# A change to a kernel

A Trainium2 kernel in raw Bass. Each change is traced through the code before it is run; then its result is given, and at the end why.

## The inputs

From the reference program:

~~~python
kernel_name = 'mk_flamingo_gated_d1_seqx_r2_3cc987'
~~~

The reference program's inputs, by name, type and shape:

~~~text
x: float32 [8, 512, 1024]
ctx_2048: float32 [8, 512, 1024]
g_xattn: float32 [1]
g_ffn: float32 [1]
L0_xattn_time_decay: float32 [1024]
L0_xattn_time_first: float32 [1024]
L0_ffn_w1: float32 [4096, 1024]
L0_ffn_b1: float32 [4096]
L0_ffn_w2: float32 [1024, 4096]
L0_ffn_b2: float32 [1024]
~~~

## The kernel

This version passes the check below. Parts that the changes do not touch are left out, as marked.

~~~python
import concourse.bass as bass
from concourse import mybir
from contextlib import ExitStack
F32 = mybir.dt.float32
BF16 = mybir.dt.bfloat16
F16 = mybir.dt.float16
ALU = mybir.AluOpType
ACT = mybir.ActivationFunctionType
AX = mybir.AxisListType.X
RMAX = bass.bass_isa.ReduceOp.max
class Chain:
    def __init__(self, eng, sem):
        self.eng, self.sem, self.base, self.n = eng, sem, 0, 0
# ... lines 14 to 23 left out
class Lagged(Chain):
    def slot(self):
        ge(self.eng, self.sem, self.base + self.n - 1)
# ... lines 27 to 32 left out
def ge(eng, sem, value):
    if not isinstance(value, int) or value > 0:
        eng.wait_ge(sem, value)
def flamingo_wkv_ffn(nc, x, ctx, g_xattn, g_ffn, time_decay, time_first, w1, b1, w2, b2, out):
    NB, T, D = x.shape
    I = w1.shape[0]
    P = 128
    NT = T // P
    NC = D // P
    NI = I // P
    HALF = D // 2
    CH = NC // 2
    NTB = NB
    G0 = 4
    NQ = NI // G0
    GT = 1024
    NG = NB * T // GT
    TB2 = 256
    NB2 = NB * T // TB2
    QMAX, QEPS, LNEPS = 127.0, 1e-8, 1e-5
    MAGIC = 12582912.0
# ... lines 54 to 60 stand in the diff
        def sb(name, shape, dt):
            return es.enter_context(nc.sbuf_tensor(name, shape, dt))
        def sem(name):
            return es.enter_context(nc.semaphore(name))
        XS = NT * D
        A_W = 16384
        E_W = A_W + NB * XS
        arena = sb("arena", [P, E_W + 3072], F32)
        def words(at, n):
            return arena[:, at:at + n]
# ... lines 71 to 77 left out
        def xqT(tb):
            return arena[:, bass.ds(tb * 2048, 2048)].bitcast(BF16).rearrange("p (c s) -> p c s", c=NC)
        KH = NI // 2
# ... lines 81 to 85 left out
        X = [A_W + b * XS for b in range(NB)]
        ROWS = words(X[6] + 2048, P)
        W2T = words(X[0], 4 * XS).bitcast(F16).rearrange("p (i h) -> p i h", i=NI)
        B11, B12, B21, B22 = (W2T[:, a * KH:(a + 1) * KH, b * 512:(b + 1) * 512] for a in range(2) for b in range(2))
        TF1, TF2, TF4 = (words(i * 4096, 4096).bitcast(F16).rearrange("p (i h) -> p i h", i=KH) for i in range(3))
        TF3 = B12
        HA1 = [form(12288, 2), form(X[5], 2)]
        HA2 = [form(14336, 2), form(X[5] + 2048, 2)]
        HS1 = [form(X[4], 1), form(X[4] + 3072, 1)]
# ... lines 95 to 107 stand in the diff
        HST = [words(X[7] + i * GT, GT) for i in range(4)]
        X2B = [words(X[7] + i * D, D) for i in range(2)]
        def h_ramp(tb):
            return arena[:, bass.ds(A_W - 2048 + tb * XS, 2048)].rearrange("p (i s) -> p i s", i=G0)
        w1T0 = words(E_W, 2048).bitcast(BF16).rearrange("p (g c i) -> p g c i", g=G0, c=NC)
# ... lines 113 to 119 stand in the diff
        bns = sb("bns", [P, NT, 12], F32)
        bnm = sb("bnm", [P, NT, 2], F32)
        NTT = NB * NT
        nm2, ss2, mx2, rs2, tq2, qs, qo = (sb(n, [P, NTT], F32) for n in
                                           ("nm2", "ss2", "mx2", "rs2", "tq2", "qs", "qo"))
        cols = sb("cols", [P, 2 * NC + NI], F32)
        td, tf_, b1c = cols[:, 0:NC], cols[:, NC:2 * NC], cols[:, 2 * NC:2 * NC + NI]
        am1, sw1, iw1, sc1 = (sb(n, [P, 2 * G0], F32) for n in ("am1", "sw1", "iw1", "sc1"))
        am2, sw2 = (sb(n, [P, NC], F32) for n in ("am2", "sw2"))
        dec, eu, lsc, lbi = (sb(n, [P, NC], F32) for n in ("dec", "eu", "lsc", "lbi"))
        one = sb("one", [P, 24], F32)
        g2, tg = one[:, 0:2], one[:, 2:4]
        eps_c, magic_c = one[:, 4:5], one[:, 5:6]
        amr, ams, y0, y1, y2c, isx, sx = (one[:, i:i + 1] for i in range(6, 13))
        hmr, hms, sh, ish, tsh, iw2 = (one[:, i:i + 1] for i in range(13, 19))
        psum = es.enter_context(nc.psum_tensor("psum", [P, 8, 512], F32))
        def bank(k):
            return psum[:, k, :]
# ... lines 138 to 158 left out
        xn_ready, qb_ready, xq_T, xq_ready = (sem(n) for n in ("xn_ready", "qb_ready", "xq_T", "xq_ready"))
        mm1, gelu, h_max = sem("mm1"), sem("gelu"), sem("h_max")
        h_st = [sem(f"h_st{i}") for i in range(4)]
        w1_ld = [sem(f"w1_ld{i}") for i in range(2)]
        w1_inv, w1_b = sem("w1_inv"), sem("w1_b")
        w1_tr = [sem(f"w1_tr{i}") for i in range(2)]
# ... lines 165 to 176 stand in the diff
        x2b_ok, o_ready = sem("x2b_ok"), sem("o_ready")
        o_st = [sem(f"o_st{i}") for i in range(2)]
        dve_own, act_own = sem("dve_own"), sem("act_own")
# ... lines 180 to 182 left out
        RAMP_GELU = G0 * NTB
        LAST = NB - 1
        EKV_DVE = (2, 3)
        X2_SUM, X2_SQUARE = (2, 3, 4, 5), (3, 4, 5, 6)
        AHEAD = 2 * NT
        H_ORDER = (0, 4, 1, 5, 2, 6, 3, 7)
# ... lines 189 to 194 stand in the diff
            return HF0[q8 - 4] if isinstance(B, int) and B == 0 and q8 >= 4 else HF[q8 % 4]
        def h_part_ld(B, q8):
            if isinstance(B, int) and B == 0:
                return (hf0_ld if q8 >= 4 else hf_ld)[q8 % 4], 16
            return hf_ld[q8 % 4], 16 * (2 * B + q8 // 4)
        with nc.Block() as block:
            @block.sync
            def _(sp):
# ... lines 203 to 205 left out
                def load_v(b, par):
                    for hf in range(2):
                        sp.dma_start(V[2 * par + hf], batch_view(ctx, b)[:, :, hf * HALF:(hf + 1) * HALF]
                                     ).then_inc(v_ld[2 * par + hf], 16)
# ... lines 210 to 220 left out
                sp.dma_start(ROWS[2 * NC:2 * NC + NI, :], b1.rearrange("(i p) -> i p", p=P)).then_inc(const_ld, 16)
# ... lines 222 to 239 left out
                for i in range(G0):
                    sp.dma_start(W1F0[i], w1[i * P:(i + 1) * P, :]).then_inc(w1a_ld, 16)
                store_x2(6, x2_st)
                store_x2(7, x2_st7)
                def store_ramp(tb, k):
                    sp.wait_ge(gelu, G0 * (tb + 1))
                    for i in range(G0):
                        sp.dma_start(h_dram[bass.ds(2 * tb, 2), :, i, :].rearrange("t p s -> p t s"),
                                     h_ramp(tb)[:, i, :].rearrange("p (t s) -> p t s", t=2)
                                     ).then_inc(h_st[k], 16)
                def transpose_w1(m, slot, par):
                    sp.wait_ge(w1_b, m + 1)
                    ge(sp, mm1, RAMP_GELU + NG * (m - 3))
                    sp.sem_inc(sp_steps, 1)
                    sp.dma_start_transpose(W1S[slot], W1B[par]).then_inc(w1_tr[par], 16)
                def transpose_w2(u, r, k):
                    sp.wait_ge(w2_b, u + 1)
# ... lines 257 to 281 stand in the diff
                                 HST[slot].rearrange("p (t s) -> p t s", t=4)).then_inc(h_st[slot], 16)
# ... lines 283 to 293 stand in the diff
                        if not first and tg == 1:
                            transpose_w2(G0 * q + jj, q, jj)
                        if first and tg == 2 and jj == 1:
                            load_w2(1)
                        if tg == 2 and jj == 3:
                            load_w2(q + 1)
                def load_h_part(B, q8):
                    k = H_ORDER[q8]
                    done = h_part_ld(B, q8)[0]
                    sp.dma_start(h_part(B, q8), h_dram[bass.ds(B, 1), :, 4 * k:4 * k + 4, :].rearrange("o p i s -> p (o i) s")
# ... lines 304 to 331 stand in the diff
                        for s in w2_tr:
                            sp.wait_ge(s, 16 * 2 * NC)
                        load_h_part(0, 3)
                        sp.wait_ge(w2_b, 4 * NC)
                        for q8 in range(4, 7):
                            load_h_part(0, q8)
# ... lines 338 to 354 stand in the diff
                def load_x2(B, tt):
                    if not isinstance(B, int) or B > 0:
                        sp.wait_ge(o_st[tt], 16 * B)
                    sp.dma_start(X2B[tt], x2_rows(x2_dram, B)[tt * P:(tt + 1) * P, :]).then_inc(x2b_ld[tt], 16)
                def store_o(B, tt):
# ... lines 360 to 365 stand in the diff
                def block_dma(B, first, last):
                    for tt in range(2):
                        if not first:
                            store_o(B - 1, tt)
# ... lines 370 to 392 left out
                for tt in range(2):
                    sp.wait_ge(o_st[tt], 16 * NB2)
            @block.gpsimd
            def _(pool):
                nc.gpsimd.memset(ROWS, 0.0).then_inc(rows_zero, 1)
                nc.gpsimd.memset(identf[:, :], 0.0).then_inc(ident_f, 1)
# ... lines 399 to 402 left out
                nc.gpsimd.tensor_copy(identb[:, :], identf[:, :]).then_inc(ident_ok, 1)
                own = Chain(pool, pool_own)
                def round_weights(dst, src, inv, done):
                    own(nc.gpsimd.tensor_scalar(src, src, inv, MAGIC, ALU.mult, ALU.add))
                    pool.sem_inc(pool_steps, 1)
                    nc.gpsimd.tensor_scalar(dst, src, 1.0, -MAGIC, ALU.mult, ALU.add).then_inc(done, 1)
# ... lines 409 to 411 left out
                def x_coefs(b, par):
# ... lines 413 to 422 left out
                    nc.gpsimd.tensor_scalar(kb[:, c], kb[:, c], 1.0, -SHIFT, ALU.mult, ALU.add).then_inc(x_coef, 1)
                POOL_LINKS = 6
                def ekv(b, gen, par, hf, tiles):
                    pool.wait_ge(v_ld[2 * par + hf], 16 * gen)
                    for t in tiles:
                        pool.wait_ge(ek_ready, NC * b + NT * hf + t + 1)
                        v = V[2 * par + hf][:, t, :]
                        nc.gpsimd.tensor_tensor(v, v, EK[hf][:, t, :], ALU.mult).then_inc(ekv_ready, 1)
                def divide(n, s):
                    pool.wait_ge(recip, n + 1)
                    nd = ND[s % 2]
                    nc.gpsimd.tensor_tensor(nd[:, 0, :], nd[:, 0, :], nd[:, 1, :], ALU.mult).then_inc(y_ready, 1)
# ... lines 435 to 459 left out
                def round_w1(m, slot, k, done):
                    pool.wait_ge(w1_inv, m + 1)
                    ge(pool, w1_tr[slot], 16 * done)
                    pool.sem_inc(pool_steps, 1)
                    round_weights(W1B[slot], W1F[slot], iw1[:, G0 + k:G0 + k + 1], w1_b)
                def round_w2(u, r, slot, k, done):
# ... lines 466 to 478 stand in the diff
                    else:
                        round_w2(G0 * q + jj, q, jj % 2, jj, 2 * q + jj // 2)
                for jj in range(G0):
                    turn_pool(1, jj)
                with pool.Fori(2, NQ - 1) as q:
                    own.enter(2 * G0, q - 2)
# ... lines 485 to 501 stand in the diff
                pool.wait_ge(brow_ok, 1)
                with pool.Fori(0, NB2) as B:
                    for tt in range(2):
                        add_bias(B, tt)
            @block.scalar
            def _(act):
                own = Chain(act, act_own)
                stat = Lagged(act, act_stat)
                def apart():
                    act.sem_inc(act_steps, 1)
# ... lines 512 to 525 left out
                def x_rsqrt(b, par):
# ... lines 527 to 531 left out
                    nc.scalar.activation(rstd[:, c], lv[:, c], ACT.Exp, scale=-0.5).then_inc(x_r0, 1)
                def exp_k(b, par, hf, tiles):
# ... lines 534 to 536 left out
                    for t in tiles:
                        c = NT * par + t
                        nc.scalar.activation(EK[hf][:, t, :], x_at(b)[:, t, hf * HALF:(hf + 1) * HALF], ACT.Exp,
                                             scale=rstd[:, c:c + 1], bias=kb[:, c:c + 1]).then_inc(ek_ready, 1)
# ... lines 541 to 547 left out
                def x2_square(b, t):
# ... lines 549 to 552 left out
                    nc.scalar.activation(SQ, x_at(b)[:, t, :].rearrange("p (a s) -> p a s", a=2), ACT.Square,
                                         bias=nm2[:, bass.ds(NT * b + t, 1)],
# ... lines 555 to 614 left out
                nc.scalar.activation(rs2[:, :], rs2[:, :], ACT.Exp, scale=-0.5).then_inc(r2_ready, 1)
                act.wait_ge(amr_ready, 2)
                own(nc.scalar.activation(y0, ams, ACT.Ln))
                nc.scalar.activation(y0, y0, ACT.Exp, scale=-0.5).then_inc(ylog_ready, 1)
# ... lines 619 to 622 left out
                def ramp_gelu(tb, i):
                    act.wait_ge(mm1, G0 * tb + i + 1)
                    apart()
                    nc.scalar.activation(h_ramp(tb)[:, i, :], bank(i), ACT.Gelu, scale=sc1[:, i:i + 1],
                                         bias=b1c[:, i:i + 1]).then_inc(gelu, 1)
# ... lines 628 to 636 left out
                        normalise(NT * tb + i + AHEAD)
                for tb in (NTB - 2, NTB - 1):
                    for i in range(G0):
# ... lines 640 to 645 stand in the diff
                    act.wait_ge(h_max, RAMP_GELU + g - 3)
                    apart()
                    nc.scalar.activation(HST[slot].rearrange("p (a s) -> p a s", a=2),
                                         psum[:, 2 * (slot % 2):2 * (slot % 2) + 2, :], ACT.Gelu,
                                         scale=sc1[:, G0 + jj:G0 + jj + 1], bias=b1c[:, bass.ds(j, 1)]).then_inc(gelu, 1)
                with act.Fori(1, NQ - 1) as q:
                    for jj in range(G0):
# ... lines 653 to 660 stand in the diff
                        nc.scalar.activation(h_part(B, q8), h_part(B, q8), ACT.Identity, scale=ish, bias=magic_c
                                             ).then_inc(hn_ready, 1)
                def seed(B):
                    act.wait_ge(mm2, 7 * B + 1)
# ... lines 665 to 675 stand in the diff
                    if more:
                        scale_h(B + 1, (0, 1))
                    seed(B)
# ... lines 679 to 681 left out
                    if more:
                        scale_h(B + 1, (4, 5))
                    copy_u2(B)
# ... lines 685 to 691 stand in the diff
                block_act(NB2 - 1, False)
            @block.vector
            def _(dve):
# ... lines 695 to 756 left out
                def prep_w1a(i):
                    dve.wait_ge(w1a_ld, 16 * G0)
                    own(nc.vector.tensor_reduce(am1[:, i:i + 1], W1F0[i], axis=AX, op=ALU.max,
                                                apply_absolute_value=True))
# ... lines 761 to 815 left out
                for t in range(NT):
                    dve.wait_ge(x2_sq, NT * LAST + t + 1)
                    nc.vector.tensor_reduce(mx2[:, NT * LAST + t:NT * LAST + t + 1], SQ_LAST[t % 2],
                                            axis=mybir.AxisListType.XY, op=ALU.max).then_inc(x2_max, 1)
# ... lines 820 to 824 left out
                nc.vector.tensor_reduce(amr, qo[:, :], axis=AX, op=ALU.max).then_inc(am_ready, 1)
# ... lines 826 to 834 left out
                nc.vector.tensor_tensor(qo[:, :], nm2[:, :], qs[:, :], ALU.mult).then_inc(q_coef, 1)
                own(nc.vector.tensor_tensor(y2c, y0, ams, ALU.mult))
                own(nc.vector.tensor_scalar(sx, y2c, 1.0 / QMAX, None, ALU.mult))
                nc.vector.tensor_scalar(sc1[:, 0:G0], sw1[:, 0:G0], sx, None, ALU.mult).then_inc(q_coef, 1)
                evict_w1a(1)
                def round_x(k, t):
# ... lines 841 to 843 left out
                    nc.vector.tensor_scalar(qb[:, t % 2, :], tb_x, MAGIC, -MAGIC, ALU.add, ALU.add).then_inc(qb_ready, 1)
                def evict_x(tb, t):
                    dve.wait_ge(xq_T, NT * tb + t + 1)
                    nc.vector.tensor_copy(xqT(tb)[:, :, t * P:(t + 1) * P], bank_t(4 + t)).then_inc(xq_ready, 1)
                def ramp_max(tb, i):
                    c = G0 * tb + i
                    dve.wait_ge(gelu, c + 1)
                    nc.vector.tensor_reduce(hmax[:, bass.ds(c, 1)], h_ramp(tb)[:, i, :], axis=AX, op=ALU.max,
                                            apply_absolute_value=True).then_inc(h_max, 1)
                def prep_w1(m, slot, k, gen):
                    col = G0 + k
                    dve.wait_ge(w1_ld[slot], 16 * gen)
                    own(nc.vector.tensor_reduce(am1[:, col:col + 1], W1F[slot], axis=AX, op=ALU.max,
                                                apply_absolute_value=True))
                    own(w_scales(am1[:, col:col + 1], sw1[:, col:col + 1], iw1[:, col:col + 1]))
                    nc.vector.tensor_scalar(sc1[:, col:col + 1], sw1[:, col:col + 1], sx, None, ALU.mult).then_inc(w1_inv, 1)
                def ramp(tb, more):
# ... lines 861 to 863 left out
                    evict_x(tb + 1, 1)
                    round_x(k + 3, 3)
                    ramp_max(tb, 0)
# ... lines 867 to 878 stand in the diff
                round_x(0, 0)
                round_x(1, 1)
                evict_w1a(2)
# ... lines 882 to 892 left out
                dve.wait_ge(h_st[0], 2 * 16 * G0)
                ramp(NTB - 2, False)
                W1_LINKS = 3
# ... lines 896 to 902 stand in the diff
                ramp_max(NTB - 1, 0)
                ramp_max(NTB - 1, 1)
                ramp_max(NTB - 1, 2)
                ramp_max(NTB - 1, 3)
                def group_max(g, slot):
                    dve.wait_ge(gelu, RAMP_GELU + g + 1)
# ... lines 909 to 915 stand in the diff
                            prep_w2(jj // 2)
                        if tg_ == 0 and not isinstance(q, int) and jj == 0:
                            prep_w2(q)
# ... lines 919 to 923 left out
                with dve.Fori(2, NQ - 1) as q:
                    own.enter(G0 * W1_LINKS + W2_LINKS, q - 2)
                    for jj in range(G0):
# ... lines 927 to 936 stand in the diff
                    if n == 3:
                        dve.wait_ge(brow_ld, 16)
                        nc.vector.tensor_scalar(BROW, BROW, tg[:, 1:2], None, ALU.mult).then_inc(brow_ok, 1)
# ... lines 940 to 955 left out
                    if n == 13:
                        dve.wait_ge(w2f_ready, 12)
                        w2_form(TF4, B21, TF2, 0)
# ... lines 959 to 965 stand in the diff
                nc.vector.reciprocal(ish, sh).then_inc(h_coef, 1)
                dve.wait_ge(h_coef, 1)
                own(nc.vector.tensor_tensor(tsh, sh, tg[:, 1:2], ALU.mult))
                def round_h(B, q8, par):
                    k = H_ORDER[q8]
# ... lines 971 to 977 stand in the diff
                                            ).then_inc(hq_ready, 1)
                def form_s13(B, par, half):
                    c = slice(8 * half, 8 * half + 8)
                    dve.wait_ge(hq_ready, 8 * B + 4 * half + 4)
                    nc.vector.tensor_tensor(HS1[par][:, c, :], HA1[par][:, 1, c, :], HA2[par][:, 1, c, :], ALU.add
                                            ).then_inc(hs_ready, 1)
                    dve.wait_ge(hs_ready, 8 * B + 4 * half + 1)
# ... lines 985 to 990 left out
                def form_s4(B, par, half):
                    c = slice(8 * half, 8 * half + 8)
                    dve.wait_ge(hs_ready, 8 * B + 4 * half + 3)
# ... lines 994 to 997 left out
                def to_out(B, k, tt, h):
                    own.sync()
                    dve.wait_ge(x2b_ok, 2 * B + tt + 1)
                    o = X2B[tt][:, h * 512:(h + 1) * 512]
                    nc.vector.tensor_tensor(o, bank(k), o, ALU.add).then_inc(o_ready, 1)
                BLOCK_LINKS = 5
                def block_dve(B, par, first, more):
                    nx = 1 - par
                    if not first:
                        dve.wait_ge(mm2, 7 * B)
# ... lines 1008 to 1012 left out
                    if more:
                        for q8 in (1, 2, 3):
                            round_h(B + 1, q8, nx)
                        form_s13(B + 1, nx, 0)
# ... lines 1017 to 1023 stand in the diff
                    to_out(B, 0, 0, 0)
                    dve.wait_ge(mm2, 7 * B + 5)
                    dve.wait_ge(e5_ok, B + 1)
                    nc.vector.tensor_tensor(bank(3), bank(2), E5, ALU.add).then_inc(c22_ok, 1)
# ... lines 1028 to 1036 left out
                    dve.wait_ge(mm2, 7 * B + 6)
# ... lines 1038 to 1042 left out
                    by_scale(1, 1)
                    if more:
                        form_s4(B + 1, nx, 1)
# ... lines 1046 to 1055 stand in the diff
                    for half in range(2):
                        nc.vector.tensor_tensor(HS2[0][:, c[half], :], HS1[0][:, c[half], :], HA1[0][:, 0, c[half], :],
                                                ALU.subtract).then_inc(hs_ready, 1)
                    for half in range(2):
                        nc.vector.tensor_tensor(HA1[0][:, 1, c[half], :], HA1[0][:, 0, c[half], :],
                                                HA1[0][:, 1, c[half], :], ALU.subtract).then_inc(hs_ready, 1)
                    dve.wait_ge(hs_ready, 4)
                    for half in range(2):
# ... lines 1064 to 1070 stand in the diff
                    dve.wait_ge(s_, 2 * 16 * G0 + 16 * (NI - G0))
                block_dve(0, 0, True, True)
                with dve.Fori(0, (NB2 - 2) // 2) as it:
# ... lines 1074 to 1078 left out
                dve.wait_ge(mm2, 7 * NB2)
# ... lines 1080 to 1082 left out
            def _(pe):
                def transposes(dst, src, n, ident):
                    for i in range(n):
                        last = nc.tensor.transpose(dst(i), src(i), ident)
# ... lines 1087 to 1089 left out
                transposes(lambda i: bank(3)[:, 0:P], lambda i: ROWS, 1, identf[:, :]).then_inc(rows_T, 1)
                def kv_transpose(b, par, c):
                    n, hf, cc = NC * b + c, c // CH, c % CH
                    if cc == 0:
                        pe.wait_ge(ekv_ready, NC * b + NT * (hf + 1) - len(EKV_DVE))
                    ge(pe, nd_ready, n - 1)
                    for a, src in enumerate((V[2 * par + hf], EK[hf])):
                        last = transposes(lambda t: bank(2 * (c % 2) + a)[:, t * P:(t + 1) * P],
                                          lambda t: src[:, t, cc * P:(cc + 1) * P], NT, identf[:, :])
                    last.then_inc(kv_T, 1)
                def y_transpose(n, s):
                    pe.wait_ge(y_ready, n + 1)
                    ge(pe, x2_ready, n - 1)
                    transposes(lambda t: bank(4 + s % 2)[:, t * P:(t + 1) * P],
                               lambda t: ND[s % 2][:, 0, t * P:(t + 1) * P], NT, identf[:, :]).then_inc(y_T, 1)
# ... lines 1105 to 1125 left out
                def xq_transpose(k, t):
                    pe.wait_ge(qb_ready, k + 1)
# ... lines 1128 to 1130 left out
                def ramp_product(tb, i):
                    ge(pe, gelu, G0 * (tb - 1) + i + 1)
                    for c in range(NC):
                        last = nc.tensor.matmul(bank(i), w1T0[:, i, c, :], xqT(tb)[:, c, :],
                                                start=(c == 0), stop=(c == NC - 1))
                    last.then_inc(mm1, 1)
# ... lines 1137 to 1151 left out
                def group_product(q, jj, tg_, g, slot):
                    pe.wait_ge(w1_tr[jj % 2], 16 * (2 * (q - 1) + jj // 2 + 1))
                    pe.wait_ge(gelu, RAMP_GELU + g - 1)
                    for c in range(NC):
                        for h in range(2):
# ... lines 1157 to 1168 stand in the diff
                                                stop=(i == KH - 1), skip_group_check=onto)
                    last.then_inc(mm2, 1)
                def block_product(B, par):
# ... lines 1172 to 1183 stand in the diff
                        pe.wait_ge(w2f_ready, 4)
                    product(1, HS1[par], TF1, False)
                    pe.wait_ge(seed_ok, B + 1)
                    pe.wait_ge(hs_ready, 4 if first else 8 * B + 7)
# ... lines 1188 to 1195 stand in the diff
                    product(2, s3, TF3, True)
                    pe.wait_ge(e5_ok, B + 1)
                    pe.wait_ge(hs_ready, 8 * B + 8)
                    product(1, HS4[par], B22, True)
# ... lines 1200 to 1228 left out
~~~

## The check

Each version is built for the chip and then run in the instruction-level simulator with its race detector on. The run must end, and the outputs must be finite and agree with the reference within bounds. A version can fail by a data race, a semaphore race, a deadlock, NaN or inf, wrong values, a read of memory that it has not written, or a refusal by the build. The simulator fills memory that was never written with NaN and refuses most reads of bytes that still belong to an earlier tile.

## Change 1, to the kernel above

~~~diff
--- before.py
+++ after.py
@@ -54,7 +54,6 @@
     SHIFT, UCAP = 40.0, 87.0
     h_dram = nc.dram_tensor("h_spill", (NB2, P, NI, TB2), F32).ap()
     x2_dram = nc.dram_tensor("x2_spill", (NB, T, D), F32).ap()
-    sw2_dram = nc.dram_tensor("sw2_row", (NC, P), F32).ap()
     def batch_view(t, b):
         return t[bass.ds(b, 1)].rearrange("o (t p) c -> p (o t) c", p=P)
     with ExitStack() as es:
@@ -95,13 +94,14 @@
         HS2 = [form(X[4] + 1024, 1), form(X[7] + 2048, 1)]
         HS4 = [form(X[4] + 2048, 1), form(X[7] + 3072, 1)]
         W1F = [words(X[4] + i * D, D) for i in range(2)]
-        W1B = [words(X[4] + 2048 + i * 512, 512).bitcast(BF16) for i in range(2)]
+        W1B = [words(X[5] + i * 512, 512).bitcast(BF16) for i in range(2)]
         W1S = [words(a, 512).bitcast(BF16).rearrange("p (c i) -> p c i", c=NC)
-               for a in (X[4] + 3072, X[4] + 3584, X[6], X[6] + 512)]
-        W2F = words(X[5], I)
+               for a in (X[5] + 1024, X[5] + 1536, X[6], X[6] + 512)]
+        W2F = arena[:, X[4] + 2048:X[4] + 2048 + 2 * XS].rearrange("p (a s) -> p a s", a=2)[:, :, 0:2048]
         HF = [words(a, 1024).rearrange("p (i s) -> p i s", i=4) for a in (E_W, E_W + 1024, E_W + 2048, X[6] + 1024)]
         U2, E5 = words(X[6], 512), words(X[6] + 512, 512)
-        HF0 = [words(X[5] + i * 1024, 1024).rearrange("p (i s) -> p i s", i=4) for i in range(4)]
+        HF0 = [words(a, 1024).rearrange("p (i s) -> p i s", i=4)
+               for a in (X[4] + 2048, X[4] + 3072, X[5] + 2048, X[5] + 3072)]
         W2B = [words(X[6] + 1024 + i * 512, 512).bitcast(F16) for i in range(2)]
         SROW = words(X[6] + 2048, D)
         BROW = words(X[6] + 3072, D)
@@ -113,7 +113,7 @@
         qb = words(E_W + 2048, 1024).bitcast(BF16).rearrange("p (a c) -> p a c", a=2)
         identf = sb("identf", [P, P], F32)
         identb = sb("identb", [P, P], BF16)
-        hmax = sb("hmax", [P, G0 * NTB + (NI - G0) * NG], F32)
+        hmax = sb("hmax", [P, G0 * NTB + (NI - G0) * NG + 1], F32)
         nm, ss, lv, rstd, rt, kb = (sb(n, [P, 2 * NT], F32) for n in
                                         ("nm", "ss", "lv", "rstd", "rt", "kb"))
         DVE_TILES, ACT_TILES = range(NT // 2), range(NT // 2, NT)
@@ -165,12 +165,12 @@
         w2_tr = [sem(f"w2_tr{i}") for i in range(2)]
         w2_ld = sem("w2_ld")
         w2_inv, w2_b = (sem(n) for n in ("w2_inv", "w2_b"))
-        sw2_st, srow_ld, brow_ld = sem("sw2_st"), sem("srow_ld"), sem("brow_ld")
+        sw2_row, srow_raw, brow_ld = sem("sw2_row"), sem("srow_raw"), sem("brow_ld")
         hm_ready, hmr_ready, h_coef, srow_ok, brow_ok = (
             sem(n) for n in ("hm_ready", "hmr_ready", "h_coef", "srow_ok", "brow_ok"))
         hf_ld = [sem(f"hf_ld{i}") for i in range(4)]
         hf0_ld = [sem(f"hf0_ld{i}") for i in range(4)]
-        hn_ready, hn0_pool, hq_ready, mm2 = (sem(n) for n in ("hn_ready", "hn0_pool", "hq_ready", "mm2"))
+        hn_ready, hn0_dve, hq_ready, mm2 = (sem(n) for n in ("hn_ready", "hn0_dve", "hq_ready", "mm2"))
         hs_ready, w2f_ready = sem("hs_ready"), sem("w2f_ready")
         seed_ok, e5_ok, u2_ok, c22_ok = (sem(n) for n in ("seed_ok", "e5_ok", "u2_ok", "c22_ok"))
         x2b_ld = [sem(f"x2b_ld{i}") for i in range(2)]
@@ -189,6 +189,7 @@
         LAST_Q = NQ - 1
         LAST_ORDER = ((0, 0), (1, 0), (0, 1), (1, 1), (2, 0), (3, 0), (2, 1), (3, 1),
                       (0, 2), (1, 2), (2, 2), (3, 2), (0, 3), (1, 3), (2, 3), (3, 3))
+        G_ALL = RAMP_GELU + NG * (NI - G0) + 1
         H_ST_ALL = 2 * 16 * G0 + 16 * (NI - G0)
         H_ST_LAST = 2 * 16 * G0 + 16 * G0 * (LAST_Q - 1)
         def h_part(B, q8):
@@ -257,25 +258,27 @@
                     sp.sem_inc(sp_steps, 1)
                     sp.dma_start_transpose(W2T[:, 8 * k:8 * k + 8, bass.ds(r * P, P)], W2B[k % 2]
                                            ).then_inc(w2_tr[k % 2], 16)
-                for tb in range(NTB - 1):
+                def load_w1(j, slot):
+                    sp.wait_ge(w1_b, j - G0 - 1)
+                    sp.dma_start(W1F[slot], w1[bass.ds(j * P, P), :]).then_inc(w1_ld[slot], 16)
+                def load_w2(r):
+                    ge(sp, w2_b, 4 * r)
+                    sp.dma_start(W2F, w2[bass.ds(r * P, P), :].rearrange("p (a s) -> p a s", a=2)).then_inc(w2_ld, 16)
+                for tb in range(NTB - 2):
                     store_ramp(tb, tb % 4)
                     if tb == 4:
                         for m in (4, 5):
                             sp.dma_start(W1F[m % 2], w1[m * P:(m + 1) * P, :]).then_inc(w1_ld[m % 2], 16)
-                sp.wait_ge(w1_b, 1)
-                sp.dma_start(W1F[0], w1[6 * P:7 * P, :]).then_inc(w1_ld[0], 16)
+                transpose_w1(0, 0, 0)
+                store_ramp(6, 2)
+                load_w1(6, 0)
+                transpose_w1(1, 1, 1)
+                load_w1(7, 1)
+                store_ramp(7, 3)
+                sp.wait_ge(h_st[1], 2 * 16 * G0)
                 sp.wait_ge(h_st[2], 2 * 16 * G0)
                 sp.wait_ge(h_max, G0 * (NTB - 1))
-                sp.dma_start(W2F, w2[0:P, :]).then_inc(w2_ld, 16)
-                transpose_w1(0, 0, 0)
-                store_ramp(7, 3)
-                transpose_w1(1, 1, 1)
-                def load_w1(j, slot):
-                    sp.wait_ge(w1_b, j - G0 - 1)
-                    sp.dma_start(W1F[slot], w1[bass.ds(j * P, P), :]).then_inc(w1_ld[slot], 16)
-                def load_w2(r):
-                    sp.wait_ge(w2_b, 4 * r)
-                    sp.dma_start(W2F, w2[bass.ds(r * P, P), :]).then_inc(w2_ld, 16)
+                load_w2(0)
                 def store_h(j, tg, g, slot):
                     sp.wait_ge(gelu, RAMP_GELU + g + 1)
                     sp.dma_start(h_dram[4 * tg:4 * tg + 4, :, bass.ds(j, 1), :].rearrange("t p o s -> p t (o s)"),
@@ -283,11 +286,14 @@
                 def turn_dma(q, jj):
                     first = isinstance(q, int)
                     j = G0 * q + jj
-                    load_w1(j + 3, (jj + 3) % 2)
+                    if first and jj == 0:
+                        transpose_w1(2, 2, 0)
                     for tg in range(NG):
                         store_h(j, tg, NG * (j - G0) + tg, tg)
                         if tg == 0:
-                            transpose_w1(G0 * (q - 1) + jj + 2, (jj + 2) % G0, jj % 2)
+                            transpose_w1(G0 * (q - 1) + jj + 3, (jj + 3) % G0, (jj + 1) % 2)
+                        if tg == 1:
+                            load_w1(j + 4, jj % 2)
                         if first and tg in (1, 2):
                             u = 2 * jj + tg - 1
                             transpose_w2(u, u // 4, u % 4)
@@ -304,28 +310,22 @@
                                  ).then_inc(done, 16)
                 for jj in range(G0):
                     turn_dma(1, jj)
-                with sp.Fori(2, NQ - 1) as q:
-                    for jj in range(G0):
-                        turn_dma(q, jj)
                 sp.wait_ge(h_st[3], 2 * 16 * G0)
                 sp.wait_ge(h_max, G0 * NTB)
                 sp.dma_start(BROW, b2.rearrange("(a n) -> a n", a=1).to_broadcast([P, D])
                              ).then_inc(brow_ld, 16)
-                load_w1(NI - 1, 1)
+                with sp.Fori(2, NQ - 1) as q:
+                    for jj in range(G0):
+                        turn_dma(q, jj)
                 for n, (jj, tg) in enumerate(LAST_ORDER):
-                    store_h(G0 * LAST_Q + jj, tg, NG * (NI - 2 * G0) + n, n % 4)
+                    store_h(G0 * LAST_Q + jj, tg, NG * (NI - 2 * G0) + n + (n == 15), n % 4)
                     if n == 0:
-                        transpose_w1(NI - G0 - 2, 2, 0)
+                        transpose_w1(NI - G0 - 1, 3, 1)
                     if n == 1:
                         for s in h_st:
                             sp.wait_ge(s, H_ST_LAST)
                         for q8 in range(3):
                             load_h_part(0, q8)
-                    if n == 2:
-                        transpose_w1(NI - G0 - 1, 3, 1)
-                        sp.wait_ge(w2_inv, NC)
-                        sp.dma_start(sw2_dram.rearrange("c p -> p c"), sw2[:, :],
-                                     allow_slow_non_contiguous=True).then_inc(sw2_st, 16)
                     if 3 <= n < 7:
                         transpose_w2(25 + n, 7, n - 3)
                     if n == 7:
@@ -338,17 +338,10 @@
                         for s in h_st[0:2]:
                             sp.wait_ge(s, H_ST_LAST + 2 * 16)
                         load_h_part(0, 7)
-                    if n == 9:
-                        sp.wait_ge(sw2_st, 16)
-                        sp.dma_start(SROW, sw2_dram.rearrange("(a c) p -> a (c p)", a=1).to_broadcast([P, D])
-                                     ).then_inc(srow_ld, 16)
-                for s in h_st:
-                    sp.wait_ge(s, H_ST_ALL)
                 sp.wait_ge(x2_st, 16 * 7)
                 sp.wait_ge(x2_st7, 16)
-                sp.wait_ge(h_max, RAMP_GELU + NG * (NI - G0))
                 def load_h(B, q8):
-                    sp.wait_ge(hq_ready, q8 + 1 if isinstance(B, int) and B == 1 and q8 < 4 else 8 * B + q8 - 3)
+                    sp.wait_ge(hq_ready, (1, 5, 5, 6)[q8] if isinstance(B, int) and B == 1 and q8 < 4 else 8 * B + q8 - 3)
                     load_h_part(B, q8)
                 def x2_rows(t, B):
                     return t.rearrange("b s c -> (b s) c")[bass.ds(B * TB2, TB2), :]
@@ -360,6 +353,8 @@
                     sp.wait_ge(o_ready, 4 * B + 3 + tt)
                     sp.dma_start(x2_rows(out, B)[tt * P:(tt + 1) * P, :], X2B[tt]).then_inc(o_st[tt], 16)
                 for tt in range(2):
+                    sp.wait_ge(h_st[tt], H_ST_ALL)
+                    sp.wait_ge(h_max, G_ALL - 4 + tt)
                     load_x2(0, tt)
                 for q8 in range(4):
                     load_h(1, q8)
@@ -466,13 +461,14 @@
                     pool.wait_ge(w2_inv, r + 1)
                     ge(pool, w2_tr[slot], 16 * done)
                     pool.sem_inc(pool_steps, 1)
-                    round_weights(W2B[slot], W2F[:, k * D:(k + 1) * D], iw2, w2_b)
-                pool.wait_ge(h_st[1], 2 * 16 * G0)
-                pool.wait_ge(h_max, 6 * G0)
+                    round_weights(W2B[slot], W2F[:, k // 2, (k % 2) * D:(k % 2 + 1) * D], iw2, w2_b)
+                pool.wait_ge(qb_ready, 6 * NT)
                 round_w1(0, 0, 0, 0)
                 round_w1(1, 1, 1, 0)
                 def turn_pool(q, jj):
-                    round_w1(G0 * (q - 1) + jj + 2, jj % 2, (jj + 2) % G0, 2 * (q - 1) + jj // 2 + 1)
+                    if isinstance(q, int) and jj == 0:
+                        round_w1(2, 0, 2, 1)
+                    round_w1(G0 * (q - 1) + jj + 3, (jj + 1) % 2, (jj + 3) % G0, 2 * (q - 1) + (jj + 1) // 2 + 1)
                     if isinstance(q, int):
                         for u in (2 * jj, 2 * jj + 1):
                             round_w2(u, u // 4, u % 2, u % 4, u // 2)
@@ -485,17 +481,11 @@
                     for jj in range(G0):
                         turn_pool(q, jj)
                 own.leave(NQ - 3)
-                round_w1(NI - G0 - 2, 0, 2, (NI - G0) // 2 - 1)
                 round_w1(NI - G0 - 1, 1, 3, (NI - G0) // 2 - 1)
                 for k in range(4):
                     round_w2(28 + k, 7, k % 2, k, 14 + k // 2)
                 pool.wait_ge(hm_ready, 1)
                 nc.gpsimd.partition_all_reduce(hms, hmr, P, RMAX).then_inc(hmr_ready, 1)
-                pool.wait_ge(h_coef, 1)
-                for q8 in (1, 3, 5, 7):
-                    pool.wait_ge(*h_part_ld(0, q8))
-                    nc.gpsimd.tensor_scalar(h_part(0, q8), h_part(0, q8), ish, MAGIC, ALU.mult, ALU.add
-                                            ).then_inc(hn0_pool, 1)
                 def add_bias(B, tt):
                     pool.wait_ge(x2b_ld[tt], 16 * (B + 1))
                     nc.gpsimd.tensor_tensor(X2B[tt], X2B[tt], BROW, ALU.add).then_inc(x2b_ok, 1)
@@ -640,6 +630,14 @@
                         ramp_gelu(tb, i)
                         if NT * tb + i + AHEAD < NTT:
                             normalise(NT * tb + i + AHEAD)
+                def last_gelu():
+                    for h in range(2):
+                        act.wait_ge(mm1, G_ALL - 1 + h)
+                        act.wait_ge(h_st[3], H_ST_ALL - 16)
+                        act.wait_ge(h_max, G_ALL - 5)
+                        apart()
+                        nc.scalar.activation(HST[3][:, h * 512:(h + 1) * 512], bank(2 + h), ACT.Gelu,
+                                             scale=sc1[:, G0 + 3:G0 + 4], bias=b1c[:, NI - 1:NI]).then_inc(gelu, 1)
                 def group_gelu(j, jj, g, slot, stored):
                     act.wait_ge(mm1, RAMP_GELU + g + 1)
                     act.wait_ge(h_st[slot], 2 * 16 * G0 + 16 * stored)
@@ -653,8 +651,13 @@
                         for tg_ in range(NG):
                             j = G0 * q + jj
                             group_gelu(j, jj, NG * (j - G0) + tg_, tg_, j - G0)
-                for n, (jj, tg_) in enumerate(LAST_ORDER):
+                for n, (jj, tg_) in enumerate(LAST_ORDER[:15]):
                     group_gelu(G0 * LAST_Q + jj, jj, NG * (NI - 2 * G0) + n, n % 4, G0 * (LAST_Q - 1) + n // 4)
+                    if n == 8:
+                        act.wait_ge(sw2_row, 1)
+                        nc.scalar.activation(SROW.rearrange("p (a s) -> p a s", a=2), psum[:, 4:6, :], ACT.Copy
+                                             ).then_inc(srow_raw, 1)
+                last_gelu()
                 def scale_h(B, parts):
                     for q8 in parts:
                         act.wait_ge(*h_part_ld(B, q8))
@@ -665,11 +668,11 @@
                     ge(act, o_ready, 4 * B)
                     nc.scalar.activation(bank(2), bank(0), ACT.Copy).then_inc(seed_ok, 1)
                 def copy_e5(B):
-                    act.wait_ge(mm2, 7 * B + 2)
+                    act.wait_ge(mm2, 3 if isinstance(B, int) and B == 0 else 7 * B + 2)
                     ge(act, c22_ok, B)
                     nc.scalar.activation(E5, bank(1), ACT.Copy).then_inc(e5_ok, 1)
                 def copy_u2(B):
-                    act.wait_ge(mm2, 7 * B + 3)
+                    act.wait_ge(mm2, 4 if isinstance(B, int) and B == 0 else 7 * B + 3)
                     ge(act, o_ready, 4 * B - 1)
                     nc.scalar.activation(U2, bank(2), ACT.Copy).then_inc(u2_ok, 1)
                 def block_act(B, more):
@@ -685,7 +688,7 @@
                     if more:
                         scale_h(B + 1, (6, 7))
                 act.wait_ge(h_coef, 1)
-                scale_h(0, (0, 2, 4, 6))
+                scale_h(0, (0, 2, 4, 6, 7))
                 block_act(0, True)
                 with act.Fori(1, NB2 - 1) as B:
                     block_act(B, True)
@@ -867,12 +870,13 @@
                     evict_x(tb + 1, 2)
                     if more:
                         round_x(k + 4, 0)
+                    else:
+                        prep_w1(0, 0, 0, 1)
                     ramp_max(tb, 1)
                     evict_x(tb + 1, 3)
                     if more:
                         round_x(k + 5, 1)
                     else:
-                        prep_w1(0, 0, 0, 1)
                         prep_w1(1, 1, 1, 1)
                     ramp_max(tb, 2)
                     ramp_max(tb, 3)
@@ -896,7 +900,8 @@
                 def prep_w2(r):
                     dve.wait_ge(w2_ld, 16 * (r + 1))
                     c = bass.ds(r, 1)
-                    own(nc.vector.tensor_reduce(am2[:, c], W2F, axis=AX, op=ALU.max, apply_absolute_value=True))
+                    own(nc.vector.tensor_reduce(am2[:, c], W2F, axis=mybir.AxisListType.XY, op=ALU.max,
+                                                apply_absolute_value=True))
                     w_scales_last = w_scales(am2[:, c], sw2[:, c], iw2)
                     w_scales_last.then_inc(w2_inv, 1)
                 W2_LINKS = 2
@@ -909,7 +914,9 @@
                     nc.vector.tensor_reduce(hmax[:, bass.ds(RAMP_GELU + g, 1)], HST[slot], axis=AX, op=ALU.max,
                                             apply_absolute_value=True).then_inc(h_max, 1)
                 def turn_dve(q, jj):
-                    prep_w1(G0 * (q - 1) + jj + 2, jj % 2, (jj + 2) % G0, 2 * (q - 1) + jj // 2 + 2)
+                    if isinstance(q, int) and jj == 0:
+                        prep_w1(2, 0, 2, 2)
+                    prep_w1(G0 * (q - 1) + jj + 3, (jj + 1) % 2, (jj + 3) % G0, 2 * (q - 1) + (jj + 1) // 2 + 2)
                     for tg_ in range(NG):
                         group_max(NG * (G0 * (q - 1) + jj) + tg_, tg_)
                         if tg_ == 0 and isinstance(q, int) and jj % 2 == 0:
@@ -927,10 +934,15 @@
                         turn_dve(q, jj)
                 own.leave(NQ - 3)
                 for n in range(NG * G0):
-                    if n < 2:
-                        prep_w1(NI - G0 - 2 + n, n, 2 + n, (NI - G0) // 2)
+                    if n == 0:
+                        prep_w1(NI - G0 - 1, 1, 3, (NI - G0) // 2)
                     if n == 15:
                         w2_form(TF4, B21, TF2, 3)
+                        for h in range(2):
+                            dve.wait_ge(gelu, G_ALL - 1 + h)
+                            nc.vector.tensor_reduce(hmax[:, G_ALL - 2 + h:G_ALL - 1 + h], HST[3][:, h * 512:(h + 1) * 512],
+                                                    axis=AX, op=ALU.max, apply_absolute_value=True).then_inc(h_max, 1)
+                        continue
                     group_max(NG * (NI - 2 * G0) + n, n % 4)
                     if n == 1:
                         prep_w2(NC - 1)
@@ -959,7 +971,7 @@
                         w2_form(TF4, B21, TF2, 1)
                     if n == 14:
                         w2_form(TF4, B21, TF2, 2)
-                dve.wait_ge(h_max, RAMP_GELU + NG * (NI - G0))
+                dve.wait_ge(h_max, G_ALL)
                 nc.vector.tensor_reduce(hmr, hmax[:, :], axis=AX, op=ALU.max).then_inc(hm_ready, 1)
                 dve.wait_ge(hmr_ready, 1)
                 own(nc.vector.tensor_scalar(sh, hms, 1.0 / QMAX, QEPS, ALU.mult, ALU.max))
@@ -971,7 +983,7 @@
                     if not isinstance(B, int) or B > 0:
                         dve.wait_ge(hn_ready, 8 * B + q8 - 3)
                     else:
-                        dve.wait_ge((hn_ready, hn0_pool)[q8 % 2], q8 // 2 + 1)
+                        dve.wait_ge((hn_ready, hn0_dve)[q8 in (1, 3, 5)], 5 if q8 == 7 else q8 // 2 + 1)
                     dst = (HA1, HA2)[k // 4][par][:, :, 4 * (k % 4):4 * (k % 4) + 4, :]
                     nc.vector.tensor_scalar(dst.rearrange("p t i s -> p i t s"),
                                             h_part(B, q8).rearrange("p i (t s) -> p i t s", t=2), -MAGIC, None, ALU.add
@@ -1017,7 +1029,7 @@
                         form_s2(B + 1, nx, 0)
                         round_h(B + 1, 4, nx)
                         form_s4(B + 1, nx, 0)
-                    dve.wait_ge(mm2, 7 * B + 4)
+                    dve.wait_ge(mm2, 2 if first else 7 * B + 4)
                     by_scale(0, 0)
                     if more:
                         round_h(B + 1, 5, nx)
@@ -1046,10 +1058,16 @@
                     to_out(B, 1, 0, 1)
                 def first_forms():
                     c = [slice(0, 8), slice(8, 16)]
+                    for q8 in (0, 2, 4, 6):
+                        if q8 < 6:
+                            hf = h_part(0, q8 + 1)
+                            dve.wait_ge(*h_part_ld(0, q8 + 1))
+                            nc.vector.tensor_scalar(hf, hf, ish, MAGIC, ALU.mult, ALU.add).then_inc(hn0_dve, 1)
+                        round_h(0, q8, 0)
+                    for q8 in (1, 3, 5, 7):
+                        round_h(0, q8, 0)
+                    dve.wait_ge(hq_ready, 8)
                     for half in range(2):
-                        for q8 in range(4 * half, 4 * half + 4):
-                            round_h(0, q8, 0)
-                        dve.wait_ge(hq_ready, 4 * half + 4)
                         nc.vector.tensor_tensor(HS1[0][:, c[half], :], HA1[0][:, 1, c[half], :], HA2[0][:, 1, c[half], :],
                                                 ALU.add).then_inc(hs_ready, 1)
                     dve.wait_ge(hs_ready, 2)
@@ -1064,7 +1082,7 @@
                         nc.vector.tensor_tensor(HS4[0][:, c[half], :], HA2[0][:, 0, c[half], :], HS2[0][:, c[half], :],
                                                 ALU.subtract).then_inc(hs_ready, 1)
                 first_forms()
-                dve.wait_ge(srow_ld, 16)
+                dve.wait_ge(srow_raw, 1)
                 nc.vector.tensor_scalar(SROW, SROW, tsh, None, ALU.mult).then_inc(srow_ok, 1)
                 dve.wait_ge(srow_ok, 1)
                 for s_ in h_st[2:]:
@@ -1157,12 +1175,27 @@
                             last = nc.tensor.matmul(bank(2 * (slot % 2) + h), W1S[jj][:, c, :],
                                                     xqT(2 * tg_ + h)[:, c, :], start=(c == 0), stop=(c == NC - 1))
                     last.then_inc(mm1, 1)
+                def scale_rows():
+                    pe.wait_ge(w2_inv, NC)
+                    for c in range(NC):
+                        last = nc.tensor.matmul(psum[:, 4 + c // 4, (c % 4) * P:(c % 4 + 1) * P],
+                                                sw2[:, c:c + 1].to_broadcast([P, P]), identf[:, :],
+                                                start=True, stop=True)
+                    last.then_inc(sw2_row, 1)
                 with pe.Fori(1, NQ - 1) as q:
                     for jj in range(G0):
                         for tg_ in range(NG):
                             group_product(q, jj, tg_, NG * (G0 * (q - 1) + jj) + tg_, tg_)
-                for n, (jj, tg_) in enumerate(LAST_ORDER):
+                for n, (jj, tg_) in enumerate(LAST_ORDER[:15]):
                     group_product(LAST_Q, jj, tg_, NG * (NI - 2 * G0) + n, n % 4)
+                    if n == 6:
+                        scale_rows()
+                pe.wait_ge(gelu, G_ALL - 3)
+                for h in range(2):
+                    for c in range(NC):
+                        last = nc.tensor.matmul(bank(2 + h), W1S[3][:, c, :], xqT(NTB - 2 + h)[:, c, :],
+                                                start=(c == 0), stop=(c == NC - 1))
+                    last.then_inc(mm1, 1)
                 def product(k, lhs, rhs, onto):
                     for i in range(KH):
                         last = nc.tensor.matmul(bank(k), lhs[:, i, :], rhs[:, i, :], start=(i == 0 and not onto),
@@ -1172,12 +1205,20 @@
                     first = isinstance(B, int) and B == 0
                     a11, s3 = HA1[par][:, 0], HA1[par][:, 1]
                     a12, a22 = HA2[par][:, 0], HA2[par][:, 1]
+                    def product_c11(lhs, rhs, onto, at):
+                        for i in range(KH):
+                            if i % 4 == 0:
+                                pe.wait_ge(hq_ready, at(i))
+                            last = nc.tensor.matmul(bank(0), lhs[:, i, :], rhs[:, i, :], start=(i == 0 and not onto),
+                                                    stop=(i == KH - 1), skip_group_check=onto)
+                        last.then_inc(mm2, 1)
                     ge(pe, o_ready, 4 * (B - 1) + 1)
-                    for i in range(KH):
-                        if i % 4 == 0:
-                            pe.wait_ge(hq_ready, 8 * B + i // 2 + 1)
-                        m1 = nc.tensor.matmul(bank(0), a11[:, i, :], B11[:, i, :], start=(i == 0), stop=(i == KH - 1))
-                    m1.then_inc(mm2, 1)
+                    if first:
+                        product_c11(a11, B11, False, lambda i: i // 4 + 1)
+                        pe.wait_ge(seed_ok, 1)
+                        product_c11(a12, B21, True, lambda i: i // 4 + 5)
+                    else:
+                        product_c11(a11, B11, False, lambda i: 8 * B + i // 2 + 1)
                     ge(pe, o_ready, 4 * (B - 1) + 3)
                     pe.wait_ge(hs_ready, 2 if first else 8 * B + 5)
                     if first:
@@ -1188,8 +1229,9 @@
                     if first:
                         pe.wait_ge(w2f_ready, 12)
                     product(2, HS2[par], TF2, True)
-                    pe.wait_ge(hq_ready, 8 * B + 8)
-                    product(0, a12, B21, True)
+                    if not first:
+                        pe.wait_ge(hq_ready, 8 * B + 8)
+                        product(0, a12, B21, True)
                     pe.wait_ge(u2_ok, B + 1)
                     if first:
                         pe.wait_ge(hs_ready, 6)
~~~

### Trace

1. Hunks in order.
- `sw2_dram` goes.
- W1B and W1S[0:2] move to X[5]. W2F becomes two 2048-word pieces. HF0 is relocated.
- `hmax` gains one column.
- Semaphores are renamed: `sw2_row`, `srow_raw`, `hn0_dve`. `G_ALL` is added.
- SP: ramp stores 6 and 7, `load_w1`, `load_w2` and the transposes are reordered. The BROW load comes earlier, the SROW DMA is removed, and the h_st/h_max waits are thinned.
- Pool: `qb_ready` replaces h_st/h_max, rounding runs one tile further ahead, and the part-0 scaling is removed.
- ACT: `last_gelu`, the SROW copy, new mm2 thresholds, and `scale_h(0, (0, 2, 4, 6, 7))`.
- DVE: `prep_w1` runs ahead, the last group is split, part scaling is added, and `round_h` gets new waits for B = 0.
- PE: `scale_rows`, the split last group, and a reordered first block.

2. Sizes. Names such as X[6] and `NT * tb + i` fit NB=8, NT=4, D=1024, NC=8, NI=32, NQ=8, NG=4, NB2=16. The arena is 49152+3072 = 52224 words, or 208896 B. The printed small tensors, rounded to 32 B, add 3296 B, for 212192 B against about 212,800 usable. `hmax` grows from 576 to 580 B, so it fits as far as printed.

3. Does the new W2F overlap live data? Its pieces are X[4]+2048..4096 and X[5]+2048..4096, which are h_ramp(5) and h_ramp(6). `load_w2(0)` follows `h_st[1]`, `h_st[2]` >= 128 and `h_max` >= 28. Those cover the stores of tb 5 and 6 and the last `ramp_max(6, 3)`. Piece `k // 2`, column `(k % 2) * D` gives the same chunk k as before.

4. W1B and W1S[0:2] sit on the lower half of x_at(5). Pool waits `qb_ready` >= 24, after the tiles of tb 5 are rounded. `transpose_w1(0)` needs `w1_b` >= 1, which follows from that. Whether the x2 store of batch 5 has finished depends on lines left out.

5. W1 pipeline, with m = tile − 4. `turn_pool` rounds m = 4(q−1)+jj+3: m=3 at q=1, jj=0; m=26 at q=6, jj=3; then 27. `done` is m//2: 1 for m=2 and 3, 13 for m=27. DVE's `gen` is m//2+1: 2 for m=2, 14 for m=27. `load_w1(j + 4)` ends at tile 31 and waits `w1_b` >= j−1, so its slot has been rounded. Could sc1 column m%4 be overwritten while group m−4 still uses it? The previous turn's `group_max` already waited for that gelu. The W1S slot is guarded by mm1 >= 32+4(m−3). Per turn the DVE link count is still four preps plus one w2.

6. Startup cycle? `transpose_w1(0)` needs DVE's `prep_w1(0)`, whose load is issued after store_ramp(4). `prep_w1(2)` needs `load_w1(6, 0)`, which waits only `w1_b` >= 1. No cycle appears.

7. Split last group: G_ALL = 145. mm1 after n=14 is 143, and the halves give 144 and 145, as `last_gelu` waits. PE reuses banks 2 and 3 after gelu >= 142, which is n=13, their last user. HST[3] is rewritten after `h_st[3]` >= 560 (27 group stores) and h_max >= 140 (n=11). hmax indices 143 and 144 fit 145 columns. The store at g=112 waits gelu >= 145. Counts agree.

8. `scale_rows`: the broadcast column as stationary times identity puts sw2[n,c] in every output row. Eight 128-column matmuls fill banks 4 and 5. Each uses `start=True` and none accumulates; the Trainium skill's PSUM page says such a start clears bits, not data, so neighbours survive. `pe.wait_ge(w2_inv, NC)` is met by `prep_w2(7)` at n=1. ACT reads after `sw2_row` into [P,2,512], matching SROW.

9. Removed SP waits: `load_x2(0, tt)` keeps h_st[tt] >= 576 and h_max >= 141+tt, the last readers of HST[0] and HST[1]. B=1 loads of parts 0..3 need ramp store 0 and tg=0 stores, on slot 0 (`h_st[0]`) only. Later parts wait hq_ready >= 9, reached after DVE waits `h_st[2:]` for 576.

10. First block: `round_h` order 0,2,4,6,1,3,5,7 gives hq 1..8. a11 waits i//4+1 and a12 waits i//4+5, and H_ORDER maps even parts to HA1 and odd ones to HA2. `load_h(1, ...)` thresholds 1,5,5,6 cover HF[0..3]. mm2 is 1 and 2 for bank 0, 3 for bank 1, 4 for bank 2, which fits `copy_e5`, `copy_u2` and the DVE wait of 2. PE overwrites bank 0 only after `seed_ok`. HS4[0] lies on HF0[0], read before `hq_ready` >= 8.

11. hn_ready counts. Pool's odd parts went to `hn0_dve`, except part 7, which ACT scales: `scale_h(0, (0, 2, 4, 6, 7))`. Each such activation does `.then_inc(hn_ready, 1)`, so block 0 now adds 5, formerly 4. Within B=0, part 7 waits 5, correct. What of B >= 1? The unchanged line is `dve.wait_ge(hn_ready, 8 * B + q8 - 3)`. For B=1, q8=0 it waits 5. With four increments before, the fifth was part (1,0). Now the fifth is part (0,7), and (1,0) is the sixth.

12. Trips. B=1, q8=3 waits 8, but its scaling makes 9. B=1, q8=7 waits 12, its own is 13. B=8, q8=0 waits 61, its own is 5+56+1 = 62. B=15, q8=7 waits 124, its own is 125. Every later round is one short.

13. Does another wait close it? `round_h(1, 0)` reads HF[0], which SP reloads after hq_ready >= 1 and ACT scales in place after `h_part_ld`. DVE already passed hn_ready >= 5 in `first_forms`. The mm2, e5_ok and h_st waits printed around it do not follow ACT's scaling of the same part: `seed_ok` comes after parts 0 and 1 in ACT's stream, but part 0's round has no printed wait on it. Parts 5, 6 and 7 have only this count too. Lines 1008 to 1012 are left out, yet the shift recurs for all eight parts of all blocks.

14. Weighing: the split group, the W1 lead and the SROW path hold by count. The surplus hn_ready increment leaves DVE's read of h_part(B, q8) for B >= 1 unordered with ACT's in-place write, and for (1,0) with the DMA load as well. No wait becomes unreachable, so a hang is not expected. hn_ready has one incrementing engine in order, so this is a memory race rather than a semaphore race. The race detector is expected to report it in the first block's look-ahead, before any output is compared.

Verdict before the run: it fails with a data race (chance of passing: 4 in 100).

### Result

The version failed with a data race.

~~~text
RaceCondition: Single-core race (core 0)
READ(arena) without proper synchronization with prior op WRITE(arena) which is Activation instruction #490, but this READ is only synchronized with Activation instructions through #489.
Prior Instruction I-2712 : ACT Activation wait:S[hf_ld0]>=32 out=[dt.float32@arena_set+49152:[[52224, 128], [1, 1024]]] in=[dt.float32@arena_set+49152:[[52224, 128], [1, 1024]], dt.float32@one_set+5:[[24, 128], [1, 1]], dt.float32@one_set+16:[[24, 128], [1, 1]], 0] func=ActivationFunctionType.Identity  update:S[hn_ready]++1
Current Instruction I-4358 : DVE TensorScalarPtr wait:S[hn_ready]>=5 out=[dt.float16@arena_set+73728:[[104448, 128], [128, 4], [2048, 2], [1, 128]]] in=[dt.float32@arena_set+49152:[[52224, 128], [1, 1024]], -12582912] op0=AluOpType.add reverse0=False op1=AluOpType.bypass reverse1=False apply_transpose=False is_tensor_scalar_addr=False is_scalar_tensor_tensor=False is_tensor_tensor_scan=False negate_second_output=False  update:S[hq_ready]++1
~~~

## Trying a fix

Steps 11 to 13 found it: I-4358 is `round_h(1, 0)`, whose `hn_ready` >= 5 is met by Activation #489, part (0,7), while #490, I-2712, still writes HF[0]. The wait must count five from block 0: `8 * B + q8 - 2`.

~~~diff
--- before.py
+++ after.py
@@ -982,5 +982,5 @@
                     k = H_ORDER[q8]
                     if not isinstance(B, int) or B > 0:
-                        dve.wait_ge(hn_ready, 8 * B + q8 - 3)
+                        dve.wait_ge(hn_ready, 8 * B + q8 - 2)
                     else:
                         dve.wait_ge((hn_ready, hn0_dve)[q8 in (1, 3, 5)], 5 if q8 == 7 else q8 // 2 + 1)
~~~

Part (B, q8) is ACT increment 5 + 8(B-1) + q8 + 1, which is the new threshold: 6 for (1,0), 125 for (15,7), the final total. No wait exceeds what ACT supplies, and block 0 keeps its own branch. ACT scales (1,0) before `seed`, so no cycle is seen in the printed lines. The remaining risk is a fault hidden behind the first, in the thinned store waits or the reordered first block. Chance of passing: 85 in 100.

The patched version passed the check.

The run confirms that the new threshold removes the reported race and that nothing else fails the check; the patched version was not run on a chip. The patch cures the fault: each later wait now counts its own part's scaling and no more. It gives up no part of the change, and part 7 stays with ACT. The printed code shows no other `hn_ready` threshold to mend. The try's formula for ACT's increments also takes parts 2 and 3 to be scaled between parts 1 and 4; their call is not printed, and lines 679 to 681 of `block_act` are left out.

## Why change 1 failed

Where each producer makes its own increment, in order on one engine, as ACT does on `hn_ready` here, a threshold on the cumulative count orders a reader after its own producer only if the count cannot reach it without that producer's increment. Here ACT alone increments `hn_ready`, in order, so the threshold must include the part's own increment and every one before it. Before the change, `scale_h(0, (0, 2, 4, 6))` gave four, so `8 * B + q8 - 3` was exact. The Trainium skill's architecture overview calls unsynchronised access by independent engines a real hazard: on a chip DVE could round values that are unscaled or not yet loaded.

The trace in hindsight. Steps 11 and 12 decided the case, and their counts hold. Step 13 looked for another wait that would cover part (1,0) and found none in print, which the message bears out.

Step 1 names Pool's removed work wrongly: it was the scaling of parts 1, 3, 5 and 7 of block 0, not of part 0. One wording in step 5 is loose: four preps plus one w2 is the DVE link count of one iteration of `q`, as `own.enter(G0 * W1_LINKS + W2_LINKS, q - 2)` shows, while inside that loop one `turn_dve(q, jj)` makes one W1 prep.

Step 4 left the x2 store of batch 5 to unprinted lines, and step 13 noted that lines 1008 to 1012 are left out. The patched version keeps the new layout and the thinned waits, and the check accepts them. What step 13 says of parts 5 to 7 and step 14 of the DMA load is likely: the message names only the ACT write of part (1,0).

To carry over. When a change adds, removes or reorders increments of a cumulative semaphore, recount every later threshold on that semaphore, including the general branch for later blocks, and not only the first block's special case.
